# Completion semaphores for the DMA-transposed quantised row tiles, and the order of the sync queue's transposes and weight loads

A Trainium2 kernel in raw Bass, reviewed for correctness before it was run.

## The reference

~~~python
import numpy as np
import jax
import jax.numpy as jnp
def _softmax(x, axis=-1):
    return jax.nn.softmax(x, axis=axis)
def _gelu(x):
    return jax.nn.gelu(x, approximate=True)
def _silu(x):
    return jax.nn.silu(x)
def _sigmoid(x):
    return jax.nn.sigmoid(x)
def _layernorm(x, axis=-1, eps=1e-05):
    m = jnp.mean(x, axis=axis, keepdims=True)
    v = jnp.var(x, axis=axis, keepdims=True)
    return (x - m) / jnp.sqrt(v + eps)
def _scatter_add(tgt, idx, src, axis=0):
    return tgt.at[idx].add(src)
def _segment_sum(src, seg, n):
    return jax.ops.segment_sum(src, seg, n)
kernel_name = 'mk_flamingo_gated_d1_seqx_r2_b094e6'
def setup_inputs(seed: int=0):
    np.random.seed(seed)
    _w = jnp.asarray
    def _rec_inputs():
        import jax
        import jax.numpy as jnp
        _rk = jax.random.key(seed)
        x = -0.000125 + 0.9999 * jax.random.normal(jax.random.fold_in(_rk, 1), (2, 1024, 2048), jnp.float32)
        _lenS = 1024 - jax.random.randint(jax.random.fold_in(_rk, 7), (2,), 0, max(1, 1024 // 4) + 1, jnp.int32)
        _lenS2 = 2048 - jax.random.randint(jax.random.fold_in(_rk, 8), (2,), 0, max(1, 2048 // 4) + 1, jnp.int32)
        _ctx_4096P = jax.random.normal(jax.random.fold_in(_rk, 11), (2, 16, 2048), jnp.float32)
        _ctx_4096c = jax.random.dirichlet(jax.random.fold_in(_rk, 511), 0.3 * jnp.ones((16,), jnp.float32), (2, 2048))
        _ctx_4096t = jnp.einsum('bsk,bkd->bsd', _ctx_4096c, _ctx_4096P)
        _ctx_4096t = _ctx_4096t * jax.lax.rsqrt(jnp.mean(jnp.square(_ctx_4096t)) + 1e-12) * 0.953939
        ctx_4096 = -5.72187e-05 + 0.999849 * (_ctx_4096t + 0.3 * jax.random.normal(jax.random.fold_in(_rk, 611), (2, 2048, 2048), jnp.float32))
        _g = jax.random.normal(jax.random.fold_in(_rk, 9001), (2, 1), jnp.float32)
        _g = jnp.sign(_g) * jnp.maximum(jnp.abs(_g), 1.0) + (_g == 0) * 1.0
        g_xattn = _g[0]
        g_ffn = _g[1]
        return (x, ctx_4096, g_xattn, g_ffn)
    x, ctx_4096, g_xattn, g_ffn = _rec_inputs()
    def _L0_xattn_setup():
        import jax, jax.numpy as jnp
        import numpy as np
        QMIN = 0.0
        QMAX = 255.0
        def fake_quant(x, scale, zp):
            s = scale.reshape(())
            z = zp.reshape(())
            q = jnp.clip(jnp.round(x / s + z), QMIN, QMAX)
            return (q - z) * s
        key = jax.random.key(seed)
        k1, k2 = jax.random.split(key)
        B, M, K, N = (4, 1024, 2048, 2048)
        x1 = jax.random.normal(k1, (B, M, K), dtype=jnp.float32)
        x2 = jax.random.normal(k2, (B, K, N), dtype=jnp.float32)
        x1_scale = jnp.full((1,), 8.0 / 255.0, dtype=jnp.float32)
        x1_zp = jnp.full((1,), 128.0, dtype=jnp.float32)
        x2_scale = jnp.full((1,), 8.0 / 255.0, dtype=jnp.float32)
        x2_zp = jnp.full((1,), 128.0, dtype=jnp.float32)
        return {'x1': x1, 'x2': x2, 'x1_scale': x1_scale, 'x1_zp': x1_zp, 'x2_scale': x2_scale, 'x2_zp': x2_zp}
    _L0_xattn_all = _L0_xattn_setup()
    _L0_xattn_in = {k: v for k, v in _L0_xattn_all.items() if k in ('x1_scale', 'x1_zp', 'x2_scale', 'x2_zp')}
    del _L0_xattn_all
    def _L0_ffn_setup():
        import jax, jax.numpy as jnp
        import numpy as np
        NUM_EXPERTS = 4
        HIDDEN = 2048
        RANK = 8
        ALPHA = 8.0
        SCALE = ALPHA / RANK
        key = jax.random.key(seed)
        ks = jax.random.split(key, 6)
        B, T, H, E, R = (4, 2048, HIDDEN, NUM_EXPERTS, RANK)
        x = jax.random.normal(ks[0], (B, T, H), dtype=jnp.float32)
        W_up = jax.random.normal(ks[1], (H, H), dtype=jnp.float32) / np.sqrt(H)
        gate_w = jax.random.normal(ks[2], (E, H), dtype=jnp.float32) / np.sqrt(H)
        expert_bias = jnp.zeros((E,), dtype=jnp.float32)
        lora_A = jax.random.normal(ks[3], (E, R, H), dtype=jnp.float32) / np.sqrt(H)
        lora_B = jax.random.normal(ks[4], (E, H, R), dtype=jnp.float32) * 0.01
        return {'x': x, 'W_up': W_up, 'gate_w': gate_w, 'expert_bias': expert_bias, 'lora_A': lora_A, 'lora_B': lora_B}
    _L0_ffn_all = _L0_ffn_setup()
    _L0_ffn_in = {k: v for k, v in _L0_ffn_all.items() if k in ('W_up', 'gate_w', 'expert_bias', 'lora_A', 'lora_B')}
    del _L0_ffn_all
    return {'x': x, 'ctx_4096': ctx_4096, 'g_xattn': g_xattn, 'g_ffn': g_ffn, 'L0_xattn_x1_scale': _L0_xattn_in['x1_scale'], 'L0_xattn_x1_zp': _L0_xattn_in['x1_zp'], 'L0_xattn_x2_scale': _L0_xattn_in['x2_scale'], 'L0_xattn_x2_zp': _L0_xattn_in['x2_zp'], 'L0_ffn_W_up': _L0_ffn_in['W_up'], 'L0_ffn_gate_w': _L0_ffn_in['gate_w'], 'L0_ffn_expert_bias': _L0_ffn_in['expert_bias'], 'L0_ffn_lora_A': _L0_ffn_in['lora_A'], 'L0_ffn_lora_B': _L0_ffn_in['lora_B']}
def reference(x, ctx_4096, g_xattn, g_ffn, L0_xattn_x1_scale, L0_xattn_x1_zp, L0_xattn_x2_scale, L0_xattn_x2_zp, L0_ffn_W_up, L0_ffn_gate_w, L0_ffn_expert_bias, L0_ffn_lora_A, L0_ffn_lora_B):
    import jax
    import jax.numpy as jnp
    def _L0_xattn_ref(x1, x2, x1_scale, x1_zp, x2_scale, x2_zp):
        import jax, jax.numpy as jnp
        import numpy as np
        QMIN = 0.0
        QMAX = 255.0
        def fake_quant(x, scale, zp):
            s = scale.reshape(())
            z = zp.reshape(())
            q = jnp.clip(jnp.round(x / s + z), QMIN, QMAX)
            return (q - z) * s
        q1 = fake_quant(x1, x1_scale, x1_zp)
        q2 = fake_quant(x2, x2_scale, x2_zp)
        return jnp.matmul(q1, q2)
    def _L0_ffn_ref(x, W_up, gate_w, expert_bias, lora_A, lora_B):
        import jax, jax.numpy as jnp
        import numpy as np
        NUM_EXPERTS = 4
        HIDDEN = 2048
        RANK = 8
        ALPHA = 8.0
        SCALE = ALPHA / RANK
        B, T, H = x.shape
        E = gate_w.shape[0]
        x_flat = x.reshape(-1, H)
        logits = x_flat @ gate_w.T + expert_bias
        top1 = jnp.argmax(logits, axis=-1)
        one_hot = jax.nn.one_hot(top1, E, dtype=x_flat.dtype)
        base_out = jnp.einsum('bth,oh->bto', x, W_up)
        z = jnp.einsum('nh,erh->ner', x_flat, lora_A)
        d = jnp.einsum('ner,ehr->neh', z, lora_B) * SCALE
        delta = jnp.einsum('neh,ne->nh', d, one_hot)
        return base_out + delta.reshape(B, T, H)
    x = x + jnp.tanh(g_xattn[0]) * _L0_xattn_ref(_layernorm(x, axis=-1), ctx_4096, L0_xattn_x1_scale, L0_xattn_x1_zp, L0_xattn_x2_scale, L0_xattn_x2_zp)
    x = x + jnp.tanh(g_ffn[0]) * _L0_ffn_ref(_layernorm(x, axis=-1), L0_ffn_W_up, L0_ffn_gate_w, L0_ffn_expert_bias, L0_ffn_lora_A, L0_ffn_lora_B)
    return x
_drawn_inputs = setup_inputs
def setup_inputs(seed=0):
    import zlib
    import numpy as np
    out = dict(_drawn_inputs(seed))
    spreads = {'L0_ffn_expert_bias': (0.0, 0.8)}
    factors = {'L0_ffn_gate_w': 8.0, 'L0_ffn_lora_A': 8.0, 'L0_ffn_lora_B': 8.0}
    for name, (base, spread) in spreads.items():
        noise = np.random.default_rng([zlib.crc32(name.encode()), seed]).standard_normal(out[name].shape)
        drawn = base * np.exp(spread * noise) if base else spread * noise
        out[name] = jnp.asarray(drawn.astype(out[name].dtype))
    for name, factor in factors.items():
        out[name] = (out[name] * factor).astype(out[name].dtype)
    return out
~~~

## The kernel before

This version failed with a semaphore race:

~~~text
SemaphoreRace: SP (I-131) increments semaphore 182:q1_transposed_by_dma from 16 to 32 and is not ordered after PE (I-8453)'s wait for it >= 16, which can be met by SP (I-124) (incremented it to 16) and also by this update: on hardware the wait may pass after either.
~~~

Parts that the change does not touch are left out, as marked.

~~~python
import concourse.bass as bass
from concourse import mybir
from contextlib import ExitStack
F32, BF16, F16, I32, I16 = (mybir.dt.float32, mybir.dt.bfloat16, mybir.dt.float16, mybir.dt.int32,
                            mybir.dt.int16)
F32R = mybir.dt.float32r
ALU = mybir.AluOpType
ACT = mybir.ActivationFunctionType
AX = mybir.AxisListType
P = 128
MAGIC = float(2 ** 23)
EPS = 1e-5
HIGH = -4096
LINKS = 9
def build(nc, x, ctx, w, b_t, scal, out):
    ROWS, D = x.shape
    TILES = ROWS // P
    KT = D // P
    PER = TILES // 2
    NB = 512
    NCH = D // NB
    KG = 4
    CT = ctx.shape[0]
    CB = CT // 2
    E, R = 4, 8
    EXT = E + E * R
    ZR = 3 * E * R
    WC = D + EXT
    CUT = [0, 416, 832, 1248, 1666, WC]
    GROUP = 8
    XB = 5
    HEAD = 4
    LEAD = 3
    KEEP = 4
    BY_PE = 2
    BY_DMA = 10
    HALF = KT // 2
    SPARE = 5
    YS = 2.0 ** 9
    WS = 2.0 ** 14
    UN = 1.0 / (YS * WS)
# ... lines 42 to 44 left out
    wrow_d = nc.dram_tensor("w_back_row", (KT, P), F32).ap()
    h_t = nc.dram_tensor("h_scratch", (TILES - KEEP, P, D), F32).ap()
# ... lines 47 to 50 left out
    ROT = (0, 1, 2, 3, 4, 7)
    es = ExitStack()
    with es:
        def sb(name, shape, dt):
            return es.enter_context(nc.sbuf_tensor(name, shape, dt))
        def sem(name):
            return es.enter_context(nc.semaphore(name))
        ARENA = 2 * KT * WC
        SHIFT = ARENA - CT * D
        arena = sb("arena", [P, ARENA], F16)
        X = sb("rows", [P, XB, D], F32)
        T = sb("normed", [P, WC], F32)
        HL = sb("halves", [P, 2, D], F16)
        YT = sb("rows_T", [P, 2, 2, KT, P], F16)
        S0 = sb("stage0", [P, WC], F32)
        with nc.sbuf_tensor("stage1", [P, WC], F32) as S1:
# ... lines 67 to 69 left out
        WR = S0[:, 0:D]
        arena_bf = arena[:, :].bitcast(BF16)
        arena_i16 = arena[:, :].bitcast(I16)
        q1T = YT[:, :, :, :, :].rearrange("p a h k m -> p (a h k m)").bitcast(BF16).rearrange(
            "p (b k m) -> p b k m", b=4, k=KT)
        def q1(t):
            return HL[:, t % 2, :].bitcast(BF16)
        def q1_i16(t):
            return HL[:, t % 2, :].bitcast(I16)
        def Q(b, n, kt):
            a = SHIFT + ((b * NCH + n) * KT + kt) * NB
            return arena_bf[:, a:a + NB]
        def Qc(c, integer=False):
            a = SHIFT + c * D
            return (arena_i16 if integer else arena_bf)[:, a:a + D]
        def early(i):
            a = SHIFT + CB * D + i * 2 * D
            return arena[:, a:a + 2 * D].bitcast(F32)
        def W(kt, half, a=0, b=WC):
            return arena[:, (2 * kt + half) * WC + a:(2 * kt + half) * WC + b]
        stage = [S0[:, 0:D], S1[:, 0:D], early(6), early(7)]
        def ctx_stage(c):
            if c < CB:
                return c % 8, early(c % 8), c - 8
            i = (c - CB) % 4 if c < CB + 12 else (c - CB) % 2
            return 8 + i, stage[i], {2: 14, 3: 15}.get(i) if c < CB + 4 else (c - 4 if c < CB + 14 else c - 2)
        loads_c = [[k for k in range(CT) if ctx_stage(k)[0] == i] for i in range(12)]
        wbuf = [T, S0, S1]
        W_LOADS = [(n, n % 3) for n in range(HALF)] + [
            (8, 2), (9, 0), (10, 1), (11, 2), (12, 0), (13, 1), (14, 2), (15, 1)] + [
            (8, 2), (9, 1), (10, 0), (11, 2), (12, 1), (13, 0), (14, 2), (15, 1)]
        def w_loaded(i):
            return 16 * sum(1 for n, k in W_LOADS[:i + 1] if k == W_LOADS[i][1])
        NS = 10
        sc = sb("scal", [P, NS], F32)
        dv = sb("derived", [P, 25], F32)
        idb = sb("ident_bf", [P, P], BF16)
        idh = sb("ident_h", [P, P], F16)
        idf = sb("ident_f", [P, P], F32)
        d1 = sb("delta1_parts", [P, 3, P], BF16)
        bn = sb("bn", [P, 2, 4, 6], F32)
        ln = sb("ln", [P, 2, 12], F32)
        rsum = sb("rsum", [P, 2], F32)
        wsum = sb("wsum", [P, KT], F32)
        wp = sb("wpow", [P, KT], F32)
        wa = sb("wscale", [P, KT], F32)
        wc = sb("wback", [P, KT], F32)
        rt = sb("route", [P, 3, E], F32)
        prio = sb("prio", [P, E], F32)
        rm = sb("route_max", [P, 2], F32)
        z0 = sb("z", [P, E * R], F32)
        zb = sb("z_stack", [P, 3, E * R], F32)
        zT = sb("z_stack_T", [ZR, P], F32)
        names = ("rs1 rs2 nrs1 c1 c2 m1 m2 dl1 dl2 tx tf coef cd ce pm PM rPM sc2 gs dh ct").split()
        V = {n: dv[:, i:i + 1] for i, n in enumerate(names)}
        s1, z1, s2, z2, gx, gf = (sc[:, i:i + 1] for i in range(6))
        bias_row = sc[:, 6:6 + E]
        def L(u, name):
            i = "mean var ve sd u au bu rstd nmr qn qs qb".split().index(name)
            return ln[:, u % 2, i:i + 1]
        bank = [es.enter_context(nc.psum_tensor(f"bank{i}", [P, NB], F32)) for i in range(8)]
        TR = [bank[5][:, :], bank[6][:, :]]
        ZP = bank[7][0:ZR, 0:P]
        s_scal = sem("scal_loaded"); s_braw = sem("b_loaded"); s_bhi = sem("b_high")
        s_bst = sem("b_stack_ready")
        s_x = [sem(f"row_tile_loaded{i}") for i in range(XB + 1)]
        s_xg = [sem(f"row_tile_loaded_by_pool{i}") for i in range(XB)]
        s_hg = [sem(f"h_tile_stored{i}") for i in range(XB + 1)]
        s_x0 = [sem(f"first_tile_part_loaded{i}") for i in range(3)]
        s_st = [sem(f"out_tile_stored{i}") for i in range(XB)]
        s_c = [sem(f"ctx_loaded{i}") for i in range(12)]
        s_w = [sem(f"w_loaded{i}") for i in range(3)]
        s_id = sem("constants_made"); s_idb = sem("ident_bf_made"); s_d1 = sem("delta1_parts_made"); s_dv = sem("derived_step"); s_tanh = sem("tanh_done")
        s_pool = sem("pool_step")
        s_bn = sem("bn_done"); s_ag = sem("aggr_done"); s_ve = sem("var_eps"); s_sd = sem("sd_done")
        s_nt = sem("newton_step"); s_sb = sem("quant_scale_ready"); s_norm = sem("normed")
        s_qi = sem("q1_rounded"); s_q1 = sem("q1_ready"); s_xp = sem("x_corrected"); s_rs = sem("row_term")
        s_tr = sem("transposed"); s_ev = sem("transposes_out")
        s_evb = sem("second_half_out")
        s_mm = sem("chunk_done"); s_epi = sem("chunk_out")
        s_cr = sem("ctx_rounded"); s_q2 = sem("ctx_ready")
        s_sum = sem("w_abs_sum"); s_wp = sem("w_pow"); s_wa = sem("w_scale"); s_hi = sem("w_high")
        s_lo = sem("w_ready")
        s_pm = sem("pow_max"); s_PM = sem("pow_max_all")
        s_yh = sem("y_high"); s_yl = sem("y_low"); s_yt = sem("yT_group"); s_ye = sem("yT_out")
        s_wc = sem("w_back_scale"); s_wr0 = sem("w_back_row_parked"); s_wr = sem("w_back_row_loaded")
        s_xt = sem("q1_transposed_by_dma"); s_dt = sem("y_transposed_by_dma")
        s_m2 = sem("chunk2_done"); s_dl = sem("delta_done"); s_rt = sem("route_step"); s_zs = sem("z_stack_ready")
        s_zt = sem("z_transposed"); s_ze = sem("zT_ready"); s_e2 = sem("chunk2_out")
        block = es.enter_context(nc.Block())
        def turn(u):
            if u >= TILES:
                u -= KEEP
            return u if u < SPARE else u - 1
        def slot(u):
            return XB if u == SPARE else turn(u) % XB
        loads = [u for u in range(2 * TILES) if not TILES <= u < TILES + KEEP]
        by_pool = [u for u in range(SPARE + 1, TILES)] + [TILES + KEEP]
        def count(u, among):
            return 16 * sum(1 for v in among if v <= u and slot(v) == slot(u))
        def Xc(u, a, b):
            return T[:, a:b] if u == SPARE else X[:, slot(u), a:b]
        def Xt(u):
            return Xc(u, 0, D)
        def loaded(u):
            if u in by_pool:
                return s_xg[slot(u)], count(u, by_pool)
            return s_x[slot(u)], count(u, [v for v in loads if v not in by_pool])
        def stored(u):
            if u < TILES:
                return s_hg[slot(u)], count(u, range(TILES - KEEP))
            return s_st[slot(u)], count(u, range(TILES, 2 * TILES))
        def former(u):
            return max(v for v in range(u) if slot(v) == slot(u) and not TILES - KEEP <= v < TILES)
        def rows_of(s):
            return TILES - KEEP + s if s < KEEP else s - KEEP
        @block.sync
        def _(sp):
            def row(u):
                if u >= TILES:
                    sp.wait_ge(*stored(former(u)))
                if u >= TILES:
                    sp.wait_ge(*stored(u - TILES - KEEP))
                    src = h_t[u - TILES - KEEP]
                else:
                    src = x_t[u]
                sp.dma_start(Xt(u), src).then_inc(s_x[slot(u)], 16)
            def ctx_tile(c):
                i, buf, frees = ctx_stage(c)
                if frees is not None and frees >= 0:
                    sp.wait_ge(s_cr, frees + 1)
                sp.dma_start(buf, ctx[c]).then_inc(s_c[i], 16)
            def load_w(i):
                n, k = W_LOADS[i]
                before = [j for j in range(i) if W_LOADS[j][1] == k]
                if not before:
                    if k:
                        sp.wait_ge(s_cr, CT)
                    else:
                        sp.wait_ge(*stored(SPARE))
                if before:
                    j = before[-1]
                    if HALF <= j < KT:
                        sp.wait_ge(s_sum, j + 1)
                    else:
                        sp.wait_ge(s_lo, j + 1 if j < HALF else j - HALF + 1)
                if i == KT + 2:
                    sp.wait_ge(s_yl, 1)
                sp.dma_start(wbuf[k][:, :], w_t[n]).then_inc(s_w[k], 16)
            sp.dma_start(sc[:, :], scal).then_inc(s_scal, 16)
            for i in range(3):
                sp.dma_start(Xc(0, i * 512, (i + 1) * 512), x_t[0, :, i * 512:(i + 1) * 512]).then_inc(s_x0[i], 16)
            sp.dma_start(Xc(0, 1536, D), x_t[0, :, 1536:D]).then_inc(s_x[0], 16)
            row(1)
            ctx_tile(0)
            ctx_tile(1)
            row(2)
            for c in range(2, 6):
                ctx_tile(c)
            row(3)
            ctx_tile(6)
            ctx_tile(7)
            for c in range(8, 14):
                ctx_tile(c)
            row(4)
            ctx_tile(14)
            ctx_tile(15)
            row(5)
            for c in range(16, CT):
                ctx_tile(c)
            def q1_transpose(t):
                sp.wait_ge(s_q1, t + 1)
                sp.wait_ge(s_mm, place[(t - 4, NCH - 1)] + 1)
                sp.dma_start_transpose(q1T[:, t % 4], q1(t)).then_inc(s_xt, 16)
            for i in range(3):
                load_w(i)
            for t in range(BY_DMA, TILES):
                q1_transpose(t)
                load_w(2 * (t - BY_DMA) + 3)
                load_w(2 * (t - BY_DMA) + 4)
            for i in range(15, KT + 8):
                load_w(i)
            sp.wait_ge(s_lo, 15)
            sp.dma_start(Braw, b_t).then_inc(s_braw, 16)
            sp.wait_ge(s_wc, 1)
            sp.dma_start(wrow_d.rearrange("k p -> p k"), wc[:, :],
                         allow_slow_non_contiguous=True).then_inc(s_wr0, 16)
            sp.wait_ge(s_wr0, 16)
            sp.wait_ge(s_lo, KT)
            sp.dma_start(WR, wrow_d.rearrange("k p -> (k p)").unsqueeze(0).to_broadcast([P, D])).then_inc(s_wr, 16)
            for s in range(BY_PE, TILES):
                if s + 3 < TILES:
                    row(TILES + s + 3)
                sp.wait_ge(s_yl, s + 1)
                sp.wait_ge(s_m2, 5 * (s - 1))
                sp.dma_start_transpose(YT[:, s % 2].rearrange("p h k m -> p (h k) m"),
                                       HL[:, :, :].rearrange("p h d -> p (h d)")).then_inc(s_dt, 16)
        @block.gpsimd
        def _(pool):
            for m in (idb, idh, idf):
                nc.gpsimd.memset(m[:, :], 0.0).then_inc(s_pool, 1)
            pool.wait_ge(s_pool, 3)
            nc.gpsimd.affine_select(out=idb[:, :], in_=idb[:, :], compare_op=ALU.not_equal, fill=1.0, base=0,
                                    pattern=[[-1, P]], channel_multiplier=1).then_inc(s_idb, 1)
            for m in (idh, idf):
                nc.gpsimd.affine_select(out=m[:, :], in_=m[:, :], compare_op=ALU.not_equal, fill=1.0, base=0,
                                        pattern=[[-1, P]], channel_multiplier=1).then_inc(s_id, 1)
            for e in range(E):
                nc.gpsimd.memset(prio[:, e:e + 1], float(E - e)).then_inc(s_id, 1)
            nc.gpsimd.memset(d1[:, :, :], 0.0).then_inc(s_id, 1)
            def row(u):
                pool.wait_ge(*stored(former(u)))
                if u >= TILES:
                    pool.wait_ge(*stored(u - TILES - KEEP))
                    src = h_t[u - TILES - KEEP]
                else:
                    src = x_t[u]
                nc.gpsimd.dma_start(Xt(u), src).then_inc(s_xg[slot(u)], 16)
            def store(t):
                pool.wait_ge(s_epi, place[(t, NCH - 1)] + 1)
                nc.gpsimd.dma_start(h_t[t], Xt(t)).then_inc(s_hg[slot(t)], 16)
            store(0)
            store(1)
            row(6)
            row(7)
            store(2)
            store(3)
            row(8)
            row(9)
            store(4)
            store(5)
            row(10)
            store(6)
            for t in range(7, TILES - KEEP):
                store(t)
                row(t + 4)
            row(TILES + KEEP)
            pool.wait_ge(s_pm, 1)
            nc.gpsimd.partition_all_reduce(V["PM"], V["pm"], P, bass.bass_isa.ReduceOp.max).then_inc(s_PM, 1)
        @block.scalar
        def _(act):
            A = nc.scalar.activation
            def sqrt(u):
                act.wait_ge(s_ve, u + 1)
                A(L(u, "sd"), L(u, "ve"), ACT.Sqrt).then_inc(s_sd, 1)
            def quant(t):
                act.wait_ge(s_sb, t + 1)
                if t >= BY_DMA + 2:
                    act.wait_ge(s_xt, 16 * (t - 1 - BY_DMA))
                elif t >= 2:
                    act.wait_ge(s_tr, 2 * (t - 1))
                A(q1_i16(t), Xt(t), ACT.Relu, bias=L(t, "qb"), scale=L(t, "qs")).then_inc(s_qi, 1)
                with act.If_ne(flag2, 0):
                    act.wait_ge(s_q1, t + 1)
                    if t > BY_DMA:
                        act.wait_ge(s_xt, 16 * (t - BY_DMA))
                    elif t >= 1:
                        act.wait_ge(s_tr, 2 * t)
                    A(q1(t + 1), q1(t), ACT.Identity, accum_out=rsum[:, 0:1]).then_inc(s_rs, 1)
                    act.wait_ge(s_rs, 2 * t + 1)
                    A(rsum[:, 1:2], rsum[:, 0:1], ACT.Identity, bias=V["ce"], scale=V["cd"]).then_inc(s_rs, 1)
                    act.wait_ge(s_rs, 2 * t + 2)
                    A(Xt(t), Xt(t), ACT.Identity, bias=rsum[:, 1:2]).then_inc(s_xp, 1)
                with act.Else():
                    act.sem_inc(s_xp, 1)
            def evac(t):
                for g in range(1 if t < HEAD else 2):
                    act.wait_ge(s_tr, 2 * t + g + 1)
                    if t >= 4:
                        act.wait_ge(s_mm, place[(t - 4, NCH - 1)] + 1)
                    A(q1T[:, t % 4, GROUP * g:GROUP * (g + 1), :].rearrange("p k m -> p (k m)"),
                      TR[g].bitcast(BF16), ACT.Copy).then_inc(s_ev, 1)
            def ctx_round(c):
                i, buf, frees = ctx_stage(c)
                act.wait_ge(s_c[i], 16 * (loads_c[i].index(c) + 1))
                if c >= CB:
                    act.wait_ge(s_cr, CB if c < CB + 12 else CB + 12)
                A(Qc(c, True), buf, ACT.Relu, bias=z2, scale=V["rs2"]).then_inc(s_cr, 1)
            def abs_sum(n):
                k = W_LOADS[n][1]
                act.wait_ge(s_w[k], w_loaded(n))
                dst = wbuf[k][:, :]
                if n < HALF:
                    act.wait_ge(s_mm, NCH * PER)
                    dst = arena[:, n * 2 * WC:(n + 1) * 2 * WC].bitcast(F32)
                A(dst, wbuf[k][:, :], ACT.Abs, accum_out=wsum[:, n:n + 1]).then_inc(s_sum, 1)
            def w_high(n):
                i = n if n < HALF else n + HALF
                k = W_LOADS[i][1]
                act.wait_ge(s_wa, n + 1 if n < HALF else KT)
                act.wait_ge(s_w[k], w_loaded(i))
                if n >= HALF:
                    act.wait_ge(s_mm, place[(TILES - 1, (n - HALF) // 2)] + 1)
                A(W(n, 0), wbuf[k][:, :], ACT.Identity, scale=wa[:, n:n + 1]).then_inc(s_hi, 1)
            def y_high(s):
                act.wait_ge(s_norm, s + 1)
                if s == 0:
                    act.wait_ge(s_xt, 16 * (TILES - BY_DMA))
                elif s <= BY_PE:
                    act.wait_ge(s_yt, 4 * s)
                    act.wait_ge(s_yl, s)
                else:
                    act.wait_ge(s_dt, 16 * (s - BY_PE))
                u = TILES + s
                if s < BY_PE:
                    A(HL[:, 0, :], Xt(u), ACT.Identity, bias=L(u, "nmr"), scale=L(u, "rstd")).then_inc(s_yh, 1)
                else:
                    A(HL[:, 0, :], T[:, 0:D], ACT.Identity, scale=L(u, "rstd")).then_inc(s_yh, 1)
            def z_out(s):
                act.wait_ge(s_zt, s + 1)
                if s >= 1:
                    act.wait_ge(s_dl, 5 * s)
                A(zT[:, :].bitcast(F32R), ZP, ACT.Copy).then_inc(s_ze, 1)
            def store2(s):
                u = TILES + s
                act.wait_ge(s_e2, 5 * (s + 1))
                act.dma_start(o_t[rows_of(s)], Xt(u)).then_inc(s_st[slot(u)], 16)
            def store_last(c0, c1):
                s = TILES - 1
                u = TILES + s
                a, b = max(CUT[c0] - EXT, 0), CUT[c1] - EXT
                act.wait_ge(s_e2, 5 * s + c1)
                act.dma_start(o_t[rows_of(s), :, a:b], Xc(u, a, b)).then_inc(s_st[slot(u)], 16)
            act.wait_ge(s_scal, 16)
            A(V["tx"], gx, ACT.Tanh).then_inc(s_tanh, 1)
            A(V["tf"], gf, ACT.Tanh).then_inc(s_tanh, 1)
            flag2 = act.alloc_register("delta2_bits")
            act.wait_ge(s_dv, 11)
            act.reg_load(flag2, V["dl2"][0:1, :].bitcast(I32))
            sqrt(0)
            quant(0)
            ctx_round(0)
            sqrt(1)
            evac(0)
            ctx_round(1)
            quant(1)
            ctx_round(2)
            sqrt(2)
            evac(1)
            quant(2)
            ctx_round(3)
            ctx_round(4)
            evac(2)
            ctx_round(5)
            sqrt(3)
            ctx_round(6)
            quant(3)
            ctx_round(7)
            ctx_round(8)
            evac(3)
            for c in range(9, 15):
                ctx_round(c)
            sqrt(4)
            ctx_round(15)
            quant(4)
            sqrt(5)
            ctx_round(16)
            quant(5)
            evac(4)
            for c in range(17, 20):
                ctx_round(c)
            def period(p, a, b, c):
                a()
                if p + 2 < TILES:
                    sqrt(p + 2)
                if p + 1 < BY_DMA:
                    evac(p + 1)
                if p + 2 < TILES:
                    quant(p + 2)
                b()
                c()
            for p in range(4, 8):
                period(p, lambda: ctx_round(3 * p + 8), lambda: ctx_round(3 * p + 9), lambda: ctx_round(3 * p + 10))
            period(8, lambda: abs_sum(0), lambda: w_high(0), lambda: abs_sum(1))
            for p in range(9, 12):
                n = 2 * p - 17
                period(p, lambda: (w_high(n), abs_sum(n + 1)), lambda: w_high(n + 1), lambda: abs_sum(n + 2))
            period(12, lambda: (w_high(7), abs_sum(8)), lambda: abs_sum(9), lambda: abs_sum(10))
            period(13, lambda: abs_sum(11), lambda: abs_sum(12), lambda: abs_sum(13))
            period(14, lambda: abs_sum(14), lambda: (sqrt(TILES), abs_sum(15)), lambda: y_high(0))
# ... lines 450 to 452 left out
            y_high(1)
            for n in range(14, KT):
                w_high(n)
            z_out(0)
# ... lines 457 to 469 left out
        def _(dve):
# ... lines 471 to 548 left out
            def clip(t):
                dve.wait_ge(s_qi, t + 1)
                v.tensor_scalar(q1(t), q1_i16(t), 255.0, V["m1"], ALU.min, ALU.add).then_inc(s_q1, 1)
            def epi(t, n):
                g = place[(t, n)]
# ... lines 554 to 558 left out
            def evac_second(t):
                dve.wait_ge(s_tr, 2 * t + 2)
                v.tensor_copy(q1T[:, t % 4, GROUP:2 * GROUP, :].rearrange("p k m -> p (k m)"),
                              TR[1].bitcast(BF16)).then_inc(s_evb, 1)
            def ctx_clip(c):
# ... lines 564 to 599 left out
            def route(s):
                base = LINKS * s
                G = bank[0][:, 0:E]
                Z = bank[0][:, E:EXT]
# ... lines 604 to 696 left out
            epi(1, 3)
            clip(5)
            epi(2, 2)
            ctx_clip(17)
            epi(3, 2)
            ctx_clip(18)
            epi(2, 3)
            ctx_clip(19)
            def w_pow(n):
                powers(n, n + 1)
            def period(p, a, b, c):
                epi(p - 1, 3)
                if p + 2 < TILES:
                    moments(p + 2)
                a()
                epi(p, 0)
                if p + 2 < TILES:
                    quant_scale(p + 2)
                epi(p, 1)
                b()
                if p + 2 < TILES:
                    clip(p + 2)
                epi(p, 2)
                c()
            def nothing():
                pass
            for p in range(4, 8):
                period(p, lambda: ctx_clip(3 * p + 8), lambda: ctx_clip(3 * p + 9), lambda: ctx_clip(3 * p + 10))
            period(8, lambda: w_pow(0), nothing, lambda: (w_low(0), w_pow(1)))
            for p in range(9, 12):
                n = 2 * p - 17
                period(p, lambda: w_low(n - 1) if n > 1 else None, lambda: (w_low(n), w_pow(n + 1)), lambda: w_pow(n + 2))
            period(12, lambda: w_low(6), lambda: w_low(7), nothing)
            period(13, nothing, nothing, nothing)
            def scales():
                powers(HALF, KT)
                dve.wait_ge(s_wa, KT)
                v.tensor_reduce(V["pm"], wp[:, :], AX.X, ALU.max).then_inc(s_pm, 1)
            period(14, lambda: moments(TILES), lambda: norm(0), scales)
            epi(14, 3)
            moments(TILES + 1)
            y_low(0)
            epi(15, 0)
            dve.wait_ge(s_PM, 1)
            step(v.reciprocal(V["rPM"], V["PM"]))
            step(v.tensor_scalar(wc[:, :], wp[:, :], V["rPM"], None, ALU.mult))
            dve.sem_inc(s_wc, 1)
            step(v.tensor_scalar(V["sc2"], V["PM"], UN, None, ALU.mult))
            step(v.tensor_tensor(V["gs"], V["sc2"], V["tf"], ALU.mult))
            w_low(8)
            epi(15, 1)
            yT_out(0, 0)
            yT_out(0, 1)
            epi(15, 2)
            yT_out(0, 2)
            yT_out(0, 3)
            epi(15, 3)
            for n in range(9, 14):
                w_low(n)
            norm(1)
            w_low(14)
            w_low(15)
            y_low(1)
            b_stack()
            route(0)
            for g in range(4):
                yT_out(1, g)
            for c in range(5):
                epi2(0, c)
            for s in range(1, TILES):
                route(s)
                if s + 1 < TILES:
                    moments(TILES + s + 1)
                    norm(s + 1)
                    y_low(s + 1)
                for c in range(5):
                    epi2(s, c)
        @block.tensor
        def _(pe):
            mmul = nc.tensor.matmul
            def half_out(t, g):
                if t >= BY_DMA:
                    pe.wait_ge(s_xt, 16 * (t - BY_DMA + 1))
                elif g and t < HEAD:
                    pe.wait_ge(s_evb, t + 1)
                else:
                    pe.wait_ge(s_ev, t + 1 if t < HEAD else HEAD + 2 * (t - HEAD) + g + 1)
            def transposes(t):
                pe.wait_ge(s_q1, t + 1)
                for g in range(2):
                    if t >= 1:
                        half_out(t - 1, g)
                    for i in range(GROUP):
                        k = GROUP * g + i
                        mm = nc.tensor.transpose(TR[g].bitcast(BF16)[:, i * P:(i + 1) * P],
                                                 q1(t)[:, k * P:(k + 1) * P], idb[:, :])
                    mm.then_inc(s_tr, 1)
            def column_term(bk, b, n):
                for i in range(3):
                    for kt in range(KT):
                        mm = mmul(bk, d1[:, i, :], Q(b, n, kt), start=False, stop=(i == 2 and kt == KT - 1),
                                  skip_group_check=True)
                return mm
            def part(t, n, k0, k1, slow):
                g = place[(t, n)]
                b = t // PER
                bk = bank[ROT[g % 6]][:, :]
                if k0 == 0 and g >= 6:
                    pe.wait_ge(s_epi, g - 5)
                for kt in range(KG * k0, KG * k1):
                    if kt % GROUP == 0 or kt == KG * k0:
                        half_out(t, kt // GROUP)
                    if (t < HEAD or t == PER) and kt % KG == 0:
                        pe.wait_ge(s_q2, (b * NCH + n) * KG + kt // KG + 1)
                    mm = mmul(bk, q1T[:, t % 4, kt, :], Q(b, n, kt), start=(kt == 0),
                              stop=(kt == KT - 1 and not slow), skip_group_check=True)
                if k1 == KG:
                    if slow:
                        if g == 0:
                            pe.wait_ge(s_d1, 1)
                        mm = column_term(bk, b, n)
                    mm.then_inc(s_mm, 1)
            def chunk(t, n, slow):
                part(t, n, 0, KG, slow)
            def stage1(slow):
                pe.wait_ge(s_idb, 1)
                transposes(0)
                part(0, 0, 0, 1, slow)
                part(0, 0, 1, 2, slow)
                transposes(1)
                part(1, 0, 0, 2, slow)
                part(0, 0, 2, 3, slow)
                part(1, 0, 2, 3, slow)
                transposes(2)
                part(2, 0, 0, 3, slow)
                for t in range(LEAD):
                    part(t, 0, 3, 4, slow)
                for k in range(3):
                    for t in range(LEAD):
                        part(t, 1, k, k + 1, slow)
                transposes(LEAD)
                for t in range(LEAD):
                    part(t, 1, 3, 4, slow)
                chunk(LEAD, 0, slow)
                chunk(LEAD, 1, slow)
                for a in (0, 2):
                    for n in range(2, NCH):
                        for t in (a, a + 1):
                            chunk(t, n, slow)
                    if a == 0:
                        transposes(HEAD)
                for t in range(HEAD, TILES):
                    for n in range(NCH):
                        chunk(t, n, slow)
                        if n == 0 and t + 1 < BY_DMA:
                            transposes(t + 1)
                        if n == 1 and t == TILES - 1:
                            y_transposes(0, 0)
                            y_transposes(0, 1)
                        if n == 2 and t == TILES - 1:
                            y_transposes(0, 2)
                            y_transposes(0, 3)
            def y_transposes(s, g):
                if g == 0:
                    pe.wait_ge(s_yl, s + 1)
                if s == 0 and g < 2:
                    half_out(BY_DMA - 1, g)
                else:
                    pe.wait_ge(s_ye, 4 * s + g - 1)
                for i in range(8):
                    h, k = i // 4, 4 * g + i % 4
# ... lines 868 to 882 left out
            def z_transposes(s):
                pe.wait_ge(s_zs, s + 1)
                if s >= 1:
                    pe.wait_ge(s_ze, s)
                nc.tensor.transpose(ZP, zb[:, :, :].rearrange("p a b -> p (a b)"), idf[:, :]).then_inc(s_zt, 1)
            def free2(s, c):
                pe.wait_ge(s_e2, 5 * (s - 1) + c + 1)
            def tile2(s):
                if s < BY_PE:
                    pe.wait_ge(s_ye, 4 * s + 4)
                else:
                    pe.wait_ge(s_dt, 16 * (s - BY_PE + 1))
                for c in range(3):
                    free2(s, c)
                    products(s, c, range(KT), True).then_inc(s_m2, 1)
                    if c == 1:
                        z_transposes(s)
                pe.wait_ge(s_ze, s + 1)
                for c in range(3):
                    lora(c)
                free2(s, 3)
                products(s, 3, range(KT), True).then_inc(s_m2, 1)
                lora(3)
                free2(s, 4)
                products(s, 4, range(KT), True).then_inc(s_m2, 1)
                lora(4)
            flag1 = pe.alloc_register("delta1_bits")
            pe.wait_ge(s_dv, 7)
            pe.reg_load(flag1, V["dl1"][0:1, :].bitcast(I32))
            with pe.If_ne(flag1, 0):
                stage1(True)
            with pe.Else():
                stage1(False)
            LATE = 11
            pe.wait_ge(s_ye, 4)
            for kt in range(LATE):
                pe.wait_ge(s_lo, kt + 1)
                for c in range(5):
                    if kt == 0 and c < NCH:
                        pe.wait_ge(s_epi, NCH * (TILES - 1) + c + 1)
                    products(0, c, [kt], kt == 0)
            pe.wait_ge(s_lo, KT)
            for c in range(5):
                products(0, c, range(LATE, KT), False).then_inc(s_m2, 1)
                if c == 1:
                    y_transposes(1, 0)
                    y_transposes(1, 1)
                if c == 3:
                    z_transposes(0)
                    y_transposes(1, 2)
                    y_transposes(1, 3)
            pe.wait_ge(s_ze, 1)
            pe.wait_ge(s_bst, 2)
            for c in range(5):
                lora(c)
            for s in range(1, TILES):
                tile2(s)
def kernel(x, ctx_4096, g_xattn, g_ffn, L0_xattn_x1_scale, L0_xattn_x1_zp, L0_xattn_x2_scale, L0_xattn_x2_zp,
# ... lines 941 to 945 left out
    B, S, D = x.shape
    E, R = L0_ffn_lora_A.shape[:2]
    arrays = {
# ... lines 949 to 953 left out
        "b_t": np.ascontiguousarray(np.tile(a(L0_ffn_lora_B).transpose(0, 2, 1).reshape(E * R, D), (3, 1))),
        "scal": np.ascontiguousarray(np.tile(np.concatenate([a(v).reshape(-1) for v in (
# ... lines 956 to 959 left out
    aps = {n: nc.dram_tensor(f"in_{n}", v.shape, mybir.dt.from_np(v.dtype), kind="ExternalInput").ap()
           for n, v in arrays.items()}
    out = nc.dram_tensor("out_0", (B * S, D), F32, kind="ExternalOutput").ap()
# ... lines 963 to 966 left out
~~~

## The change

Row tiles 10 to 15 are quantised and then transposed by DMA from the sync queue, and all six transposes used to count on one semaphore. The change gives even and odd tiles a semaphore each, so two transposes that may be in flight together never feed the same count. A helper `by_dma(engine, t)` computes the right semaphore and target for every waiter. The sync queue is also written out explicitly, with the weight loads spaced differently between the transposes.

~~~diff
--- before.py
+++ after.py
@@ -152,9 +152,9 @@
         s_lo = sem("w_ready")
         s_pm = sem("pow_max"); s_PM = sem("pow_max_all")
         s_yh = sem("y_high"); s_yl = sem("y_low"); s_yt = sem("yT_group"); s_ye = sem("yT_out")
         s_wc = sem("w_back_scale"); s_wr0 = sem("w_back_row_parked"); s_wr = sem("w_back_row_loaded")
-        s_xt = sem("q1_transposed_by_dma"); s_dt = sem("y_transposed_by_dma")
+        s_xt = [sem(f"q1_transposed_by_dma{i}") for i in range(2)]; s_dt = sem("y_transposed_by_dma")
         s_m2 = sem("chunk2_done"); s_dl = sem("delta_done"); s_rt = sem("route_step"); s_zs = sem("z_stack_ready")
         s_zt = sem("z_transposed"); s_ze = sem("zT_ready"); s_e2 = sem("chunk2_out")
         block = es.enter_context(nc.Block())
         def turn(u):
@@ -180,8 +180,10 @@
                 return s_hg[slot(u)], count(u, range(TILES - KEEP))
             return s_st[slot(u)], count(u, range(TILES, 2 * TILES))
         def former(u):
             return max(v for v in range(u) if slot(v) == slot(u) and not TILES - KEEP <= v < TILES)
+        def by_dma(engine, t):
+            engine.wait_ge(s_xt[t % 2], 16 * ((t - BY_DMA) // 2 + 1))
         def rows_of(s):
             return TILES - KEEP + s if s < KEEP else s - KEEP
         @block.sync
         def _(sp):
@@ -239,16 +241,26 @@
                 ctx_tile(c)
             def q1_transpose(t):
                 sp.wait_ge(s_q1, t + 1)
                 sp.wait_ge(s_mm, place[(t - 4, NCH - 1)] + 1)
-                sp.dma_start_transpose(q1T[:, t % 4], q1(t)).then_inc(s_xt, 16)
+                sp.dma_start_transpose(q1T[:, t % 4], q1(t)).then_inc(s_xt[t % 2], 16)
             for i in range(3):
                 load_w(i)
-            for t in range(BY_DMA, TILES):
-                q1_transpose(t)
-                load_w(2 * (t - BY_DMA) + 3)
-                load_w(2 * (t - BY_DMA) + 4)
-            for i in range(15, KT + 8):
+            q1_transpose(10)
+            load_w(3)
+            q1_transpose(11)
+            load_w(4)
+            q1_transpose(12)
+            load_w(5)
+            load_w(6)
+            q1_transpose(13)
+            load_w(7)
+            load_w(8)
+            q1_transpose(14)
+            load_w(9)
+            load_w(10)
+            q1_transpose(15)
+            for i in range(11, KT + 8):
                 load_w(i)
             sp.wait_ge(s_lo, 15)
             sp.dma_start(Braw, b_t).then_inc(s_braw, 16)
             sp.wait_ge(s_wc, 1)
@@ -314,16 +326,16 @@
                 A(L(u, "sd"), L(u, "ve"), ACT.Sqrt).then_inc(s_sd, 1)
             def quant(t):
                 act.wait_ge(s_sb, t + 1)
                 if t >= BY_DMA + 2:
-                    act.wait_ge(s_xt, 16 * (t - 1 - BY_DMA))
+                    by_dma(act, t - 2)
                 elif t >= 2:
                     act.wait_ge(s_tr, 2 * (t - 1))
                 A(q1_i16(t), Xt(t), ACT.Relu, bias=L(t, "qb"), scale=L(t, "qs")).then_inc(s_qi, 1)
                 with act.If_ne(flag2, 0):
                     act.wait_ge(s_q1, t + 1)
                     if t > BY_DMA:
-                        act.wait_ge(s_xt, 16 * (t - BY_DMA))
+                        by_dma(act, t - 1)
                     elif t >= 1:
                         act.wait_ge(s_tr, 2 * t)
                     A(q1(t + 1), q1(t), ACT.Identity, accum_out=rsum[:, 0:1]).then_inc(s_rs, 1)
                     act.wait_ge(s_rs, 2 * t + 1)
@@ -363,9 +375,10 @@
                 A(W(n, 0), wbuf[k][:, :], ACT.Identity, scale=wa[:, n:n + 1]).then_inc(s_hi, 1)
             def y_high(s):
                 act.wait_ge(s_norm, s + 1)
                 if s == 0:
-                    act.wait_ge(s_xt, 16 * (TILES - BY_DMA))
+                    by_dma(act, TILES - 2)
+                    by_dma(act, TILES - 1)
                 elif s <= BY_PE:
                     act.wait_ge(s_yt, 4 * s)
                     act.wait_ge(s_yl, s)
                 else:
@@ -775,9 +788,9 @@
         def _(pe):
             mmul = nc.tensor.matmul
             def half_out(t, g):
                 if t >= BY_DMA:
-                    pe.wait_ge(s_xt, 16 * (t - BY_DMA + 1))
+                    by_dma(pe, t)
                 elif g and t < HEAD:
                     pe.wait_ge(s_evb, t + 1)
                 else:
                     pe.wait_ge(s_ev, t + 1 if t < HEAD else HEAD + 2 * (t - HEAD) + g + 1)
~~~

## The check

The check is the build for the chip, then a run in the instruction-level simulator with its race detector on. The run must end, and the outputs must be finite and agree with the reference within bounds. The ways it can end:

A. it passes
B. a data race: two accesses to the same memory (SBUF, PSUM or DRAM) that nothing orders, a PSUM bank conflict among them
C. a semaphore race: a wait that different increments can meet, or an increment or clear that is not ordered with a wait and can change what the wait sees
D. deadlock or hang: instructions wait on each other for ever, whether the build finds the cycle, the simulator stops, or the run times out
E. NaN or inf turns up in an output or on the way
F. wrong values: finite, but they differ from the reference by more than the check allows
G. a read of memory that was never written or still holds another tile's data, or an access out of bounds
H. the build refuses the kernel: no space, an operand or instruction that the hardware rules do not allow, or a check of the builder such as low-precision accumulation
I. the chip stops the program with an error

## The review, before the run

Sizes: ROWS = 2048, so TILES = 16; KT = 16, HALF = 8, BY_DMA = 10.

**Semaphore counts.** `s_xt[0]` receives 16, 32, 48 from tiles 10, 12, 14, and `s_xt[1]` the same from 11, 13, 15. `by_dma` asks for `16 * ((t - BY_DMA) // 2 + 1)`, which gives 16, 16, 32, 32, 48, 48. These match. `y_high(0)` waits for 14 and 15, so both semaphores are at 48.

**Order of two transposes on one semaphore.** `q1_transpose(12)` waits `s_q1 >= 13`, so it follows `clip(12)`. That follows `quant(12)`, which has waited for transpose 10. The same holds for 13 after 11, 14 after 12 and 15 after 13. Two DMAs on one semaphore are therefore never in flight together, which was the old fault.

`clip(12)` also follows `epi(10, 1)`, so PE's first waits on tile 10 come before update 12. The repeated waits in chunks (10,2) and (10,3) are not ordered before it. PE has already passed the same target and update 10 precedes update 12, so they should be harmless. A very strict detector could still object.

**Buffers.** `q1T[:, t % 4]` is rewritten only after `s_mm` shows chunk (t-4, 3) finished. `HL[:, t % 2]` is rewritten by `quant(t)` only after transpose t-2. Weight buffers are still guarded by `s_lo` or `s_sum` in `load_w`. No shape, dtype or arithmetic changes.

**Sync queue order against the Scalar engine's order.** This place deserves the least trust. The queue is in order, so each load now sits behind the transposes written before it. Each load has to be issued before ACT needs it for a later `quant`:

- Load 3 sits before transpose 11. ACT uses it in period 9 at c, after `quant(11)`. Safe.
- Load 4 follows transpose 11, which needs `clip(11)` in period 9. `abs_sum(4)` is in period 10 at a. Safe.
- Loads 5 and 6 follow transpose 12, which needs `clip(12)` in period 10. `abs_sum(5)` is in period 10 at c, after `quant(12)`, and `abs_sum(6)` is in period 11 at a. Safe.
- Loads 7 and 8 follow transpose 13. `abs_sum(7)` is in period 11 at c and `abs_sum(8)` in period 12 at a. Safe.
- Loads 9 and 10 follow transpose 14. `abs_sum(9)` and `abs_sum(10)` are in period 12 at b and c, after `quant(14)`. Safe.
- Load 11 is in `for i in range(11, KT + 8)`, after `q1_transpose(15)`. ACT runs `period(13, lambda: abs_sum(11), ...)`, and `a()` comes before `quant(p + 2)`, which is `quant(15)`. Not safe.

The last case closes a cycle:

1. `abs_sum(11)` has k = 2. Slot 2 is loaded at indices 2, 5, 8 and 11, so `w_loaded(11)` is 64. Loads 2, 5 and 8 bring `s_w[2]` only to 48, so ACT waits for load 11.
2. SP issues load 11 only after `q1_transpose(15)`, which waits `s_q1 >= 16`.
3. The sixteenth `s_q1` increment is `clip(15)`, and DVE waits `s_qi >= 16` for it.
4. The sixteenth `s_qi` increment is `quant(15)`, which stands after `abs_sum(11)` in ACT's stream.

No other visible code increments `s_w[2]`, `s_q1` or `s_qi` to break this. In the old order load 11 came right after `q1_transpose(14)`, so the cycle is new. PE then starves as well, because DVE is held at `clip(15)` and stops evacuating banks.

The build has no reason to refuse this, since the waits are hand-written. The run should stop in period 13 with SP, ACT and DVE waiting on one another. A race report on the repeated PE waits is the only visible competitor that could come earlier.

Chances: A 3%, B 2%, C 9%, D 83%, E 0.5%, F 1%, G 0.5%, H 0.5%, I 0.5%.

Forecast: D.

## The result

The version deadlocked.

~~~text
DeadlockException: Deadlock detected!
simulate(): machine quiescent with 15 timeline(s) still parked — deadlock:
  core 0 I-13075: parked on DeviceAcquire { device: Engine { engine: Pool, component: WAIT_STAGE }, role: OTHER, parts: DeviceParts { mask: 65535, mode: 0 } }
  core 0 I-154: parked on SemWait { wait: SyncWait { sync_type: semaphore, id: 158, ant_name: Some("q1_ready"), wait_mode: sem_ge_imm, wait_value: Some(16), wait_reg: None }, receive_overhead_ns: 0 }
  core 0 I-1746: parked on SemWait { wait: SyncWait { sync_type: semaphore, id: 153, ant_name: Some("sd_done"), wait_mode: sem_ge_imm, wait_value: Some(16), wait_reg: None }, receive_overhead_ns: 7 }
  core 0 I-1748: parked on DeviceAcquire { device: Engine { engine: DVE, component: WAIT_STAGE }, role: OTHER, parts: DeviceParts { mask: 65535, mode: 0 } }
  core 0 I-1750: parked on DeviceAcquire { device: Engine { engine: DVE, component: WAIT_STAGE }, role: OTHER, parts: DeviceParts { mask: 65535, mode: 0 } }
  core 0 I-1752: parked on DeviceAcquire { device: Engine { engine: DVE, component: WAIT_STAGE }, role: OTHER, parts: DeviceParts { mask: 65535, mode: 0 } }
  core 0 I-1753: parked on DeviceAcquire { device: Engine { engine: DVE, component: WAIT_STAGE }, role: OTHER, parts: DeviceParts { mask: 65535, mode: 0 } }
  core 0 I-1755: parked on DeviceAcquire { device: Engine { engine: DVE, component: WAIT_STAGE }, role: OTHER, parts: DeviceParts { mask: 65535, mode: 0 } }
  core 0 I-1757: parked on DeviceAcquire { device: Engine { engine: DVE, component: WAIT_STAGE }, role: OTHER, parts: DeviceParts { mask: 65535, mode: 0 } }
  core 0 I-333: parked on SemWait { wait: SyncWait { sync_type: semaphore, id: 173, ant_name: Some("pow_max"), wait_mode: sem_ge_imm, wait_value: Some(1), wait_reg: None }, receive_overhead_ns: 35 }
  core 0 I-772: parked on DeviceAcquire { device: Engine { engine: Activation, component: WAIT_STAGE }, role: OTHER, parts: DeviceParts { mask: 65535, mode: 0 } }
  core 0 I-772: parked on SemWait { wait: SyncWait { sync_type: semaphore, id: 143, ant_name: Some("w_loaded2"), wait_mode: sem_ge_imm, wait_value: Some(64), wait_reg: None }, receive_overhead_ns: 8 }
  core 0 I-774: parked on DeviceAcquire { device: Engine { engine: Activation, component: WAIT_STAGE }, role: OTHER, parts: DeviceParts { mask: 65535, mode: 0 } }
  core 0 I-776: parked on DeviceAcquire { device: Engine { engine: Activation, component: WAIT_STAGE }, role: OTHER, parts: DeviceParts { mask: 65535, mode: 0 } }
[cut]
~~~

## The repair

A later version passed the same check. Against the failing version:

~~~diff
--- before.py
+++ after.py
@@ -252,20 +252,21 @@
             q1_transpose(12)
             load_w(5)
             load_w(6)
             q1_transpose(13)
             load_w(7)
             load_w(8)
             q1_transpose(14)
             load_w(9)
             load_w(10)
+            load_w(11)
             q1_transpose(15)
-            for i in range(11, KT + 8):
+            for i in range(12, KT + 8):
                 load_w(i)
             sp.wait_ge(s_lo, 15)
             sp.dma_start(Braw, b_t).then_inc(s_braw, 16)
             sp.wait_ge(s_wc, 1)
             sp.dma_start(wrow_d.rearrange("k p -> p k"), wc[:, :],
                          allow_slow_non_contiguous=True).then_inc(s_wr0, 16)
             sp.wait_ge(s_wr0, 16)
             sp.wait_ge(s_lo, KT)
             sp.dma_start(WR, wrow_d.rearrange("k p -> (k p)").unsqueeze(0).to_broadcast([P, D])).then_inc(s_wr, 16)
~~~

## Why

**The fault.** The rewritten sync queue places load 11 behind the transpose of tile 15:

`q1_transpose(15)`
`for i in range(11, KT + 8):`

The Scalar engine needs that load earlier. Its stream has `period(13, lambda: abs_sum(11), ...)`, and `period` runs `a()` first, then `sqrt(p + 2)`, then `quant(p + 2)`. So the code order on that engine is `abs_sum(11)`, `sqrt(15)`, `quant(15)`.

**The counts.** In `W_LOADS`, slot 2 is filled by indices 2, 5, 8, 11 and later ones. `w_loaded(11)` is therefore 4 × 16 = 64, while the loads issued before tile 15's transpose bring `s_w[2]` only to 48. The report shows `w_loaded2` with `wait_value: Some(64)` at I-772. In the visible code only `abs_sum(11)` asks for that value.

**The cycle, with each place in code order:**

1. SP: `q1_transpose(15)` stands before `load_w(11)` and waits `s_q1 >= 16`. The report shows I-154 parked on `q1_ready` at 16.
2. DVE: `period(13, ...)` runs `quant_scale(15)` before `clip(15)`, and `clip(15)` gives the sixteenth `s_q1`. The report shows I-1746 parked on `sd_done` at 16, with I-1748 to I-1757 queued at DVE's wait stage.
3. ACT: `sqrt(15)` gives the sixteenth `s_sd`, because `sqrt(0)` to `sqrt(15)` each add one. It stands after `abs_sum(11)`.
4. ACT: `abs_sum(11)` waits for load 11, which stands behind step 1.

SP thus waits for DVE, DVE for ACT, and ACT for SP. The line that waits on `s_sd` is left out. Its place before `clip(15)` is inferred from the period's order and from the DVE entries beside I-1746.

The Pool wait on `pow_max` is a consequence: `s_pm` is raised in `scales`, in DVE's period 14.

**Why the old order did not have this cycle.** In the old loop, t = 14 issued loads 2·4 + 3 = 11 and 12, so load 11 came before tile 15's transpose. The rewrite moved it one transpose later.

**The repair.** `load_w(11)` now stands before `q1_transpose(15)`. Its own guard is `s_sum >= 9`, since slot 2 was last filled by load 8. That count is met by `abs_sum(8)` at the start of ACT's period 12. ACT can then pass `abs_sum(11)` and reach `sqrt(15)` and `quant(15)`.

The change to `range(12, KT + 8)` only keeps load 11 from being issued twice. Load 12 may stay behind the transpose, because `abs_sum(12)` is `b` of period 13 and follows `quant(15)`. This is a cure: it breaks the cycle itself.

**What has nothing to do with it.** The two `s_xt` semaphores and `by_dma` are unchanged by the repair, and the repaired version passed with them under the race detector. No run of the old queue order combined with the split semaphores is shown, so whether the reordering was needed at all is not settled.

## On a chip

It would hang on a chip too: the waits are real semaphore waits, each queue reaches them in program order, and no other visible increment can meet them. The Trainium skill's page "Debugging Trainium Hangs" names an unsatisfiable set of semaphore waits as a cause of kernel hangs. No chip run is shown.

## The review in hindsight

The review was right in letter and cause. The deciding step was to list each load's place on the sync queue against its use in ACT's `period`, which left one entry where the use comes first: "`a()` comes before `quant(p + 2)`, which is `quant(15)`. Not safe." The 64 is the wait value in the report; the 48 is counted from the code.

The cycle it drew through `s_qi` holds by the visible code, but DVE's stop was placed a step too late: the review wrote "DVE is held at `clip(15)`". The report shows a wait for `sd_done` at 16, so DVE stopped before that clip. The visible order already pointed there: ACT's `period` issues `sqrt(p + 2)` after `a()`, and DVE's `period` calls `quant_scale(p + 2)` before `clip(p + 2)`. The exact `s_sd` wait is in left-out lines. The cycle has the same ends either way.

The doubt about PE's repeated waits on the split semaphores is closed by the repaired version, which kept them and passed.

## What to carry to other kernels

When loads and dependent transfers on one in-order queue are reordered, list every load with the transfers now in front of it, and check that no consumer needs the load before it produces what those transfers wait for, directly or through another engine. Check the first load after the last transfer as carefully as the ones between. A fix for a semaphore race that also moves instructions has to be checked for deadlock separately from the semaphore counts.
